# A change to a kernel

A Trainium2 kernel in raw Bass. Each change is traced through the code before it is run; then its result is given, and at the end why.

## The inputs

From the reference program:

~~~python
kernel_name = 'mk_seq_preln_d4_jaxref_r8_a78c78'
~~~

The reference program's inputs, by name, type and shape:

~~~text
L0_attn_x: float32 [16, 256, 128]
L0_attn_Wq: float32 [128, 1024]
L0_attn_Wk: float32 [128, 1024]
L0_attn_Wv: float32 [128, 1024]
L0_attn_Wg: float32 [128, 1024]
L0_attn_Wo: float32 [1024, 128]
L0_attn_w1: float32 [128, 342]
L0_attn_w2: float32 [128, 342]
L0_attn_w3: float32 [342, 128]
L0_attn_g_attn: float32 [128]
L0_attn_g_ffn: float32 [128]
L0_ffn_weight: float32 [128, 128]
L0_ffn_bias: float32 [128]
L1_attn_Wq: float32 [128, 128]
L1_attn_bq: float32 [128]
L1_attn_Wk: float32 [128, 128]
L1_attn_bk: float32 [128]
L1_attn_Wv: float32 [128, 128]
L1_attn_bv: float32 [128]
L1_attn_Wo: float32 [128, 128]
L1_attn_bo: float32 [128]
L1_ffn_wg: float32 [128, 8]
L1_ffn_w1: float32 [8, 128, 512]
L1_ffn_b1: float32 [8, 512]
L1_ffn_w2: float32 [8, 512, 128]
L1_ffn_b2: float32 [8, 128]
L2_attn_Wq: float32 [128, 128]
L2_attn_Wk: float32 [128, 128]
L2_attn_Wv: float32 [128, 128]
L2_attn_Wo: float32 [128, 128]
L2_ffn_ln1_g: float32 [128]
L2_ffn_ln1_b: float32 [128]
L2_ffn_w1: float32 [512, 128]
L2_ffn_b1: float32 [512]
L2_ffn_ln2_g: float32 [512]
L2_ffn_ln2_b: float32 [512]
L2_ffn_w2: float32 [128, 512]
L2_ffn_b2: float32 [128]
L3_attn_ln_gamma: float32 [128]
L3_attn_ln_beta: float32 [128]
L3_attn_W_in: float32 [128, 512]
L3_attn_b_in: float32 [512]
L3_attn_conv_w: float32 [4, 256]
L3_attn_conv_b: float32 [256]
L3_attn_W_x: float32 [256, 96]
L3_attn_W_dt: float32 [64, 256]
L3_attn_b_dt: float32 [256]
L3_attn_A_log: float32 [256, 16]
L3_attn_D: float32 [256]
L3_attn_W_out: float32 [256, 128]
L3_attn_b_out: float32 [128]
L3_ffn_router_w: float32 [128, 8]
L3_ffn_router_b: float32 [8]
L3_ffn_w1: float32 [8, 128, 512]
L3_ffn_b1: float32 [8, 512]
L3_ffn_w2: float32 [8, 512, 128]
L3_ffn_b2: float32 [8, 128]
L3_ffn_ln_g: float32 [128]
L3_ffn_ln_b: float32 [128]
~~~

## The kernel

This version passes the check below. Parts that the changes do not touch are left out, as marked.

~~~python
from contextlib import ExitStack
import concourse.bass as bass
import numpy as np
from concourse import mybir
F32 = mybir.dt.float32
BF16 = mybir.dt.bfloat16
I32 = mybir.dt.int32
U32 = mybir.dt.uint32
ALU = mybir.AluOpType
ACT = mybir.ActivationFunctionType
AXX = mybir.AxisListType.X
ds = bass.ds
P = 128
SEQ = 256
NSEQ = 16
NTILE = NSEQ * SEQ // P
LN_EPS = 1e-5
ROUND = 1.5 * 2.0 ** 23
HEADS, DK, DFF = 16, 64, 342
HP = HEADS // 2
FC, FW = 3, DFF // 3
# ... lines 22 to 52 left out
def constants():
# ... lines 54 to 59 left out
    mid = np.where(same & (loc_t >= half) & (loc_u >= half) & (u <= t), 1.0, 0.0)
# ... lines 61 to 65 left out
    first = both + [from_to(half, P), from_to(blk + half, P)]
# ... lines 67 to 88 left out
    c["part_signs"] = np.concatenate([np.where((r >= n * NS) & (r < 3 * NS), -1.0, 0.0) for n in (1, 2)], 1)
    own = np.where(t <= u, 0.0, -3e38)
    c["causal"] = np.concatenate([own, np.zeros((P, P)), own], 1)
    return {k: np.ascontiguousarray(v if v.dtype == np.int32 else v.astype(np.float32)) for k, v in c.items()}
def seq_cols(s):
# ... lines 94 to 116 stand in the diff
            pool.affine_select(out=g.ident[:, :], in_=g.ident[:, :], compare_op=ALU.not_equal, fill=1.0,
# ... lines 118 to 128 stand in the diff
class Norm:
    def __init__(self, g, sb, sig, eps2=None):
        self.g, self.eps2 = g, eps2
        self.t = sb("norm_t", [P, NTILE])
        self.t2 = sb("norm_t2", [P, NTILE])
        self.sum_ready, self.rs_ready = sig("norm_sum"), sig("norm_rs")
        self.sum2_ready, self.rs2_ready = sig("norm_sum2"), sig("norm_rs2")
        self.both_ready = sig("norm_both")
    def vector(self, dve):
        g = self.g
        var = g.mv[:, :].rearrange("p (t k) -> p t k", k=2)[:, :, 1]
        dve.tensor_scalar(self.t[:, :], var, LN_EPS, None, ALU.add).then_inc(self.sum_ready, 1)
        dve.wait_ge(self.rs_ready, 1)
        if self.eps2 is None:
            return
        dve.tensor_tensor(self.t2[:, :], var, g.rs[:, :], ALU.mult).then_inc(self.sum2_ready, 1)
        dve.wait_ge(self.sum2_ready, 1)
        dve.tensor_tensor(self.t2[:, :], self.t2[:, :], g.rs[:, :], ALU.mult).then_inc(self.sum2_ready, 1)
        dve.wait_ge(self.sum2_ready, 2)
        dve.tensor_scalar(self.t2[:, :], self.t2[:, :], self.eps2, None, ALU.add).then_inc(self.sum2_ready, 1)
        dve.wait_ge(self.rs2_ready, 1)
        dve.tensor_tensor(g.rs12[:, :], g.rs2[:, :], g.rs[:, :], ALU.mult).then_inc(self.both_ready, 1)
        dve.wait_ge(self.both_ready, 1)
    def gpsimd(self, pool):
        g = self.g
        pool.wait_ge(self.sum_ready, 1)
        pool.tensor_tensor(g.rs[:, :], self.t[:, :], g.neg_half[:, 0:NTILE], ALU.pow).then_inc(self.rs_ready, 1)
        if self.eps2 is not None:
            pool.wait_ge(self.sum2_ready, 3)
            pool.tensor_tensor(g.rs2[:, :], self.t2[:, :], g.neg_half[:, 0:NTILE], ALU.pow)\
                .then_inc(self.rs2_ready, 1)
# ... lines 160 to 163 left out
class Finish:
    def __init__(self, g, sb, sig, n=2):
        self.g = g
        self.st = [sb(f"fin_st{u}", [P, 2, 6]) for u in range(n)]
        self.mv = [sb(f"fin_mv{u}", [P, 4]) for u in range(n)]
        self.st_ready, self.mv_ready = sig("fin_st", n), sig("fin_mv", n)
    def vector(self, dve, u, i, s, x_ready):
        g = self.g
        wait_apart(dve, g, x_ready, i + 1)
        for h in range(2):
            ins = dve.bn_stats(self.st[u][:, h, :], g.x[:, ds(s * (2 * P) + h * P, P)])
        ins.then_inc(self.st_ready[u], 1)
        wait_apart(dve, g, self.st_ready[u], i + 1)
        for h in range(2):
            ins = dve.bn_aggr(self.mv[u][:, 2 * h:2 * h + 2], self.st[u][:, h, :])
        ins.then_inc(self.mv_ready[u], 1)
        dve.wait_ge(self.mv_ready[u], i + 1)
        dve.tensor_copy(g.mv[:, ds(s * 4, 4)], self.mv[u][:, :])
def gla(nc, g):
    sb, sig = Space(nc, "gla"), Signals(nc, "gla")
    pb = g.pb
# ... lines 185 to 191 stand in the diff
    vs = [g.e1_w2[:, 4 * k:4 * k + 4, :, :].rearrange("p (a e) c d -> p a (e c d)", a=2) for k in R]
    az = sb("az", [P, 2, HEADS * DK])
    sq = [sb(f"sq{k}", [P, 512]) for k in R]
    tok = {kind: [sb(f"{kind}tok{k}", [P, 2, HEADS * DK]) for k in R] for kind in "qk"}
    ss = sb("ss", [P, 2, 2, HEADS])
    rnk, rnq = sb("rnk", [P, 2, HEADS]), sb("rnq", [P, 2, HEADS])
    NE = P + 4
    KQ = 2
# ... lines 200 to 208 stand in the diff
     ss_ready, bound_ready, rnk_ready, rnq_ready, v_psum, v_ready, ktok_ready, qtok_ready, qs_ready, qk_psum, e_psum, ex_ready,
     mid_ready, qkx_ready, s_psum, sc_ready, o_psum, o_ready, y_psum, y_ready) = [sig(n) for n in names]
    copied = {"k": ktok_ready, "q": qtok_ready}
    def first(s):
        return isinstance(s, int) and s == 0
    def at(s, hp):
        return s * HP + (hp + 1)
    PLAN = {0: ("y", "h"), 1: ("k0", "k1", "k2"), 2: ("k3", "q0", "q1"), 3: ("q2", "q3"), 4: ("z0", "z1"), 5: ("z2", "z3"),
            6: ("v0", "v1"), 7: ("v2", "v3")}
    ORDER = [item for step in range(HP) for item in PLAN[step]]
# ... lines 219 to 229 left out
    def bank_free(s, item):
# ... lines 231 to 238 left out
        kind, c = kind_of(ORDER[i])
# ... lines 240 to 245 left out
    def pe_item(pe, s, k, item):
        if item == "y" and no_result(s):
            return
        PB = bank_of(item)
        for sem, value in bank_free(s, item):
            pe.wait_ge(sem, value)
        kind, c = kind_of(item)
        if kind == "h":
            pe.wait_ge(hn_ready, s + 1)
            for t in range(2):
                ins = pe.transpose(PB[:, t * P:(t + 1) * P], hn[:, t, :], g.ident[:, :])
            ins.then_inc(h_psum, 1)
        elif kind == "y":
            pe_result(pe, s - LAG, 1 - k, PB)
# ... lines 260 to 265 stand in the diff
                      start=True, stop=True).then_inc(psum, 1)
    def pe_result(pe, s, k, PB):
        pe.wait_ge(o_ready, at(s, HP - 1))
        for t in range(2):
            for hp in range(HP):
                ins = pe.matmul(PB[:, t * P:(t + 1) * P], oT[k][:, hp, t * P:(t + 1) * P], g.Wo[:, hp, :],
                                start=(hp == 0), stop=(hp == HP - 1))
        ins.then_inc(y_psum, 1)
    def act_item(act, s, k, item):
        PB = bank_of(item)
# ... lines 276 to 282 stand in the diff
            act.wait_ge(z_psum, s * 4 + (c + 1))
            act.activation(chunk_out(az, c), PB[:, :], ACT.Abs).then_inc(za_ready, 1)
            act.wait_ge(za_ready, s * 4 + (c + 1))
            act.activation(chunk_out(az, c), chunk_out(az, c), ACT.Exp, scale=-1.0).then_inc(ze_ready, 1)
        if item == "z3":
            act.wait_ge(ze_ready, s * 4 + 4)
            act.activation(az[:, :, :], az[:, :, :], ACT.Ln, bias=1.0).then_inc(zl_ready, 1)
        if kind == "k" or kind == "q":
            act.wait_ge(k_psum if kind == "k" else q_psum, s * 4 + (c + 1))
            part = chunk_out(tok[kind][k], c)
            act.activation(part, PB[:, :], ACT.Copy).then_inc(copied[kind], 1)
# ... lines 294 to 296 left out
            act.wait_ge(copied[kind], s * 4 + (c + 1))
            act.activation(sq[c % 2][:, :], part, ACT.Square).then_inc(sq_ready, 1)
    def dve_item(dve, s, k, item):
        if item == "y" and no_result(s):
            return
        PB = bank_of(item)
        kind, c = kind_of(item)
        if kind == "z":
            dve.wait_ge(za_ready, s * 4 + (c + 1))
            dve.tensor_scalar(chunk_out(lna[k], c), PB[:, :], 0.0, None, ALU.min).then_inc(zm_ready, 1)
        if kind == "k" or kind == "q":
            dve.wait_ge(sq_ready, summed_before(s, kind, c) + 1)
            dve.tensor_reduce(ss[:, int(kind == "k"), c // 2, (c % 2) * 8:(c % 2 + 1) * 8],
                              sq[c % 2][:, :].rearrange("p (h d) -> p h d", d=DK), AXX, ALU.add).then_inc(ss_ready, 1)
        if kind == "v":
            if c == 0:
                dve.wait_ge(rnk_ready, s + 1)
            dve.wait_ge(v_psum, s * 4 + (c + 1))
            dve.tensor_tensor(chunk_out(vs[k], c).rearrange("p (h d) -> p h d", d=DK),
                              PB[:, :].rearrange("p (h d) -> p h d", d=DK),
                              rnk[:, c // 2, (c % 2) * 8:(c % 2 + 1) * 8].unsqueeze(2).broadcast_to([P, 8, DK]),
                              ALU.mult).then_inc(v_ready, 1)
        if kind == "y":
            dve_result(dve, s - LAG, PB)
# ... lines 321 to 326 stand in the diff
                              mean_of(g, s * 2 + t), scale_of(g.rs, s * 2 + t), ALU.subtract, ALU.mult)
        normalised(dve, g, hn, s, g.rs12).then_inc(hn_ready, 1)
    def pe_project(pe, s, k, hp):
        ch = slice(hp * P, (hp + 1) * P)
        if hp >= 1 or not first(s):
            pe.wait_ge(mid_ready, at(s, hp - 1))
        if hp == 0:
            pe.wait_ge(ktok_ready, s * 4 + 4)
        pe.wait_ge(qs_ready, at(s, hp))
        for j, kind in enumerate("kq"):
            for t in range(2):
                ins = pe.transpose(QK[:, j * 256 + t * P:j * 256 + (t + 1) * P], tok[kind][k][:, t, ch],
# ... lines 339 to 344 stand in the diff
            ins = pe.matmul(EX[:, t * NE:(t + 1) * NE], lna[k][:, t, ch], g.gate_sums[:, t, :], start=True, stop=True)
        ins.then_inc(e_psum, 1)
    HALVES = [slice(0, 64), slice(64, 128)]
    def pe_scores(pe, s, hp):
        b = hp % 2
        km, qm = [mid[b][:, j * 256:(j + 1) * 256].rearrange("p (t c) -> p t c", t=2) for j in range(KQ)]
# ... lines 351 to 387 left out
    def act_exponentials(act, s, hp):
# ... lines 389 to 393 left out
        act.activation(ex[b][:, 0, :, 0:P], EX[:, 0:2 * NE].rearrange("p (t e) -> p t e", t=2)[:, :, 0:P], ACT.Exp,
                       scale=-1.0).then_inc(ex_ready, 1)
    def act_context(act, s, k, hp):
        act.wait_ge(o_psum, at(s, hp))
# ... lines 398 to 403 stand in the diff
        dve.tensor_tensor(mid[b][:, 0:4 * P].rearrange("p (j t c) -> p j t c", j=KQ, t=2),
                          QK[:, :].rearrange("p (j t c) -> p j t c", j=KQ, t=2), ex[b][:, :, :, 0:P],
                          ALU.mult).then_inc(mid_ready, 1)
        dve.wait_ge(mid_ready, at(s, hp))
        early_k_late_q = mid[b][:, 0:5 * P].rearrange("p (j r) -> p j r", j=KQ)[:, :, 0:256]\
# ... lines 409 to 423 left out
        for step in range(HP):
# ... lines 425 to 432 left out
        for step in range(HP):
# ... lines 434 to 476 left out
    def dve_body(dve, s, k, nxt, step):
# ... lines 478 to 480 left out
        if step == 0 and not (isinstance(nxt, int) and nxt == NSEQ):
            dve_tokens(dve, nxt)
        for n, item in enumerate(items):
            if n == 1 and over(s, step, 1):
                sb_, _, hb = back(s, k, step, 1)
                dve_seen(dve, sb_, hb)
            if isinstance(nxt, int) and nxt == NSEQ and step:
# ... lines 488 to 493 stand in the diff
    def dve_end(dve):
        dve_seen(dve, NSEQ - 1, HP - 1)
        dve_result(dve, NSEQ - 1, bank_of("y"))
    with nc.Block() as block:
        @block.sync
        def _(sp):
# ... lines 500 to 520 stand in the diff
                pool.wait_ge(bound_ready, s * 2 + (2 - j))
                pool.tensor_tensor(out, ss[:, j, :, :], halves(g.neg_half[:, 0:2 * HEADS]), ALU.pow).then_inc(done, 1)
            def scaled_queries(s, k):
                pool.wait_ge(rnq_ready, s + 1)
                for hp in range(HP):
                    rows = tok["q"][k][:, :, hp * P:(hp + 1) * P].rearrange("p t (h d) -> p t h d", d=DK)
                    pool.tensor_tensor(rows, rows, rnq[:, :, 2 * hp:2 * hp + 2].unsqueeze(3).broadcast_to([P, 2, 2, DK]),
                                       ALU.mult).then_inc(qs_ready, 1)
            def log_gates(s, k):
                pool.wait_ge(zl_ready, s + 1)
                pool.wait_ge(zm_ready, s * 4 + 4)
# ... lines 532 to 550 stand in the diff
def swiglu(nc, g):
    sb, sig = Space(nc, "ffn"), Signals(nc, "ffn")
    U = range(2)
    st = [sb(f"st{u}", [P, 2, 6]) for u in U]
    mv = [sb(f"mv{u}", [P, 2, 2]) for u in U]
# ... lines 556 to 558 left out
    hT = [sb(f"hT{u}", [P, SEQ]) for u in U]
# ... lines 560 to 564 left out
    prep, loads = sig("prep"), sig("loads")
# ... lines 566 to 568 left out
    A, B, C = [[g.pb[3 * u + n] for u in U] for n in range(3)]
# ... lines 570 to 584 left out
    def dve_token_square(dve, s, u):
# ... lines 586 to 588 left out
        dve.tensor_tensor(ms[u][:, :], mv[u][:, :, 0], mv[u][:, :, 0], ALU.mult).then_inc(m2_ready, 1)
# ... lines 590 to 594 left out
        for part in (dve_token_stats, dve_token_moments, dve_token_square, dve_token_power):
# ... lines 596 to 602 left out
    def dve_narrow(dve, s, u):
        dve.tensor_tensor(m[u][:, 2, :], e[u][:, 2, :], B[u][0:FW, 256:512], ALU.mult).then_inc(m_ready, 1)
# ... lines 605 to 646 left out
    def pool_rs(pool, s, u):
# ... lines 648 to 650 left out
        pool.tensor_tensor(rr[u][:, :], ms[u][:, :], g.neg_half[:, 0:2], ALU.pow).then_inc(rr_ready, 1)
# ... lines 652 to 658 left out
    def act_tokens(act, s, u):
# ... lines 660 to 662 left out
        act.activation(hT[u][:, :], TR[:, 0:256], ACT.Copy).then_inc(hT_ready, 1)
    def act_silu(act, s, u):
# ... lines 665 to 668 left out
        act.activation(e[u][:, 0:2, :], halves(A[u][0:FW, :]), ACT.Silu).then_inc(silu_ready, 1)
# ... lines 670 to 709 left out
    with nc.Block() as block:
        @block.sync
        def _(sp):
            for dst, src in g.moe_loads:
                sp.dma_start(dst, src).then_inc(loads, 16)
            sp.wait_ge(loads, 16 * len(g.moe_loads))
        @block.vector
        def _(dve):
            dve_tokens(dve, 0, 0)
            for w in (g.w1, g.w2):
                dve.tensor_scalar(w[:, :], w[:, :], g.g_ffn[:, 0:1], None, ALU.mult).then_inc(prep, 1)
# ... lines 721 to 752 left out
        def _(pe):
            pe_tokens(pe, 0, 0)
            pe.wait_ge(prep, 2)
# ... lines 756 to 769 left out
    def step(self, f, apart=None):
# ... lines 771 to 782 left out
        ins = dve.tensor_scalar(out[:, h, :], g.x[:, ds(s * (2 * P) + h * P, P)], mean_of(g, s * 2 + h),
                                scale_of(scale, s * 2 + h), ALU.subtract, ALU.mult)
# ... lines 785 to 817 left out
def mx_linear(nc, g):
    sb, sig = Space(nc, "mx"), Signals(nc, "mx")
    U = range(2)
    fin = Finish(g, sb, sig)
    var = sb("var", [P, NTILE])
# ... lines 823 to 829 left out
    var_ready, rs_ready, nmr_ready = sig("var"), sig("rs"), sig("nmr")
# ... lines 831 to 835 left out
    early = slice(0, 4)
    later = slice(4, NTILE)
    with nc.Block() as block:
        @block.vector
        def _(dve):
            moments = g.mv[:, :].rearrange("p (t k) -> p t k", k=2)
            dve.tensor_scalar(var[:, :], moments[:, :, 1], LN_EPS, None, ALU.add).then_inc(var_ready, 1)
            dve.wait_ge(rs_ready, 1)
# ... lines 844 to 848 left out
            dve.wait_ge(rs_ready, 2)
# ... lines 850 to 852 left out
            x_in = [xn[u][:, :, :].rearrange("p a b -> p (a b)") for u in U]
# ... lines 854 to 871 left out
        def _(pool):
            pool.wait_ge(var_ready, 1)
            for part in (early, later):
                pool.tensor_tensor(g.rs[:, part], var[:, part], g.neg_half[:, part], ALU.pow).then_inc(rs_ready, 1)
        @block.scalar
        def _(act):
# ... lines 878 to 886 left out
            def transposed(i):
                for u in U:
                    act.wait_ge(xT_psum[u], i + 1)
                    act.activation(xT[u][:, :], T[u][:, 0:256], ACT.Copy).then_inc(xT_ready[u], 1)
            def added(i):
                for u in U:
                    s = i * 2 + u
                    act.wait_ge(o_psum[u], i + 1)
                    act.activation(g.x[:, seq_cols(s)], O[u][:, 0:256], ACT.Copy).then_inc(x_ready[u], 1)
# ... lines 896 to 898 left out
            act.activation(wT[:, :], T[0][:, 0:P], ACT.Copy).then_inc(wT_ready, 1)
# ... lines 900 to 936 left out
def causal_attention(nc, g):
    sb, sig = Space(nc, "ca"), Signals(nc, "ca")
    U = range(2)
    QS = float(P) ** -0.5
    var, nmr = sb("var", [P, NTILE]), sb("nmr", [P, NTILE])
# ... lines 942 to 953 left out
    early, later = slice(0, 4), slice(4, NTILE)
# ... lines 955 to 1011 left out
    def act_tokens(act, s, u):
# ... lines 1013 to 1015 left out
        act.activation(xT[u][:, :], XT[:, 0:256], ACT.Copy).then_inc(xT_ready, 1)
# ... lines 1017 to 1029 left out
    def act_weights(act, s, u):
# ... lines 1031 to 1033 left out
        act.activation(pT[u][:, :], PT[:, 0:384], ACT.Copy).then_inc(pT_ready, 1)
    def act_context(act, s, u):
# ... lines 1036 to 1038 left out
        act.activation(cT[u][:, :], CB[:, 0:256], ACT.Copy).then_inc(cT_ready, 1)
# ... lines 1040 to 1128 left out
        step(eng, 0, 0, back=False)
# ... lines 1130 to 1135 left out
    with nc.Block() as block:
        @block.vector
        def _(dve):
            moments = g.mv[:, :].rearrange("p (t k) -> p t k", k=2)
            dve.tensor_scalar(var[:, :], moments[:, :, 1], LN_EPS, None, ALU.add).then_inc(var_ready, 1)
            dve.tensor_scalar(bqs[:, :], g.l1_bq[:, :], QS, None, ALU.mult).then_inc(bq_ready, 1)
            for part, tiles in enumerate((early, later)):
                dve.wait_ge(rs_ready, part + 1)
# ... lines 1144 to 1162 left out
        def _(pool):
            pool.wait_ge(var_ready, 1)
            for tiles in (early, later):
                pool.tensor_tensor(g.rs[:, tiles], var[:, tiles], g.neg_half[:, tiles], ALU.pow).then_inc(rs_ready, 1)
# ... lines 1167 to 1194 left out
E_N, HID = 8, 512
HC = HID // P
GT = 4
# ... lines 1198 to 1205 left out
def router(nc, g, name, w, bias, by_weight, cap, queue):
    sb, sig = Space(nc, name), Signals(nc, name)
    U = range(2)
    var, nmr, bias_p = sb("var", [P, NTILE]), sb("nmr", [P, NTILE]), sb("bias", [P, E_N])
# ... lines 1210 to 1222 left out
    var_ready, rs_ready, nmr_ready, bias_psum, bias_ready = sig("var"), sig("rs"), sig("nmr"), sig("biasp"), sig("bias")
# ... lines 1224 to 1234 left out
    slots_ready, sent = sig("slots"), nc.alloc_semaphore(f"{name}_sent")
# ... lines 1236 to 1241 left out
    base = sb("base", [P, E_N])
# ... lines 1243 to 1252 left out
    def per_tile(ap, tiles=slice(0, NTILE)):
        return ap[:, tiles].unsqueeze(2).broadcast_to([P, tiles.stop - tiles.start, E_N])
    def per_expert(ap, tiles=slice(0, NTILE)):
# ... lines 1256 to 1262 left out
    with nc.Block() as block:
        @block.vector
        def _(dve):
            moments = g.mv[:, :].rearrange("p (t k) -> p t k", k=2)
            dve.tensor_scalar(var[:, :], moments[:, :, 1], LN_EPS, None, ALU.add).then_inc(var_ready, 1)
            for k in range(len(rows) if not by_weight else 0):
                dve.tensor_copy(row_ids(k), g.ids[:, k, :])
            for part, tiles in enumerate(parts):
                dve.wait_ge(rs_ready, part + 1)
# ... lines 1272 to 1282 left out
            m, s1, p1, p2, w1, w2 = b2
# ... lines 1284 to 1592 left out
def experts(nc, g, name, w1, b1, w2, b2, last, cap, queue, results):
    sb, sig = Space(nc, name), Signals(nc, name)
# ... lines 1595 to 1598 left out
    XR, YR = (4, 4) if last else (3, 4)
# ... lines 1600 to 1605 left out
    part, acc = [sb(f"part{b}", [P, GT, P]) for b in B3], [sb(f"acc{b}", [P, GT, P]) for b in B3]
    st, mv = [sb(f"st{b}", [P, GT, 6]) for b in B3], [sb(f"mv{b}", [P, GT, 2]) for b in B3]
    rs, ve, nmr = [[sb(f"{n}{b}", [P, GT]) for b in B3] for n in ("rs", "ve", "nmr")]
    func = ACT.Gelu if last else ACT.Relu
    x_loaded, half_loaded = sig("xl", XR), [sig(f"xh{h}", XR) for h in range(2)]
    sent = [nc.alloc_semaphore(f"{name}_sent{k}") for k in range(YR)]
    t_psum, xT_ready, y_psum, y_ready = sig("tp"), sig("xT"), sig("yp"), sig("y")
    h_psum, h_ready = sig("hp", HC), sig("h", HC)
# ... lines 1614 to 1620 left out
    with nc.Block() as block:
        def cols_of(i):
            return slice(i * GT * P, (i + 1) * GT * P)
        def column(i, j):
            return slice((i * GT + j) * P, (i * GT + j + 1) * P)
# ... lines 1626 to 1707 left out
        def _(act):
# ... lines 1709 to 1715 left out
            def first(i):
                act.wait_ge(back[i % 3], 32 * (i // 3 + 1))
                if i >= 3:
                    act.wait_ge(sum_ready, i - 2)
                for t in range(GT):
                    ins = act.activation(part[i % 3][:, t, :], got[i % 3][0][:, t, :], ACT.Copy,
                                         scale=g.gate[:, 0, i * GT + t:i * GT + t + 1])
                ins.then_inc(part_ready, 1)
# ... lines 1724 to 1860 left out
RH, HD = 16, 8
# ... lines 1862 to 1870 left out
        step = places[1] - places[0] if len(places) > 1 else 1
# ... lines 1872 to 1877 left out
def rope_attention(nc, g):
    sb, sig = Space(nc, "ra"), Signals(nc, "ra")
    var, var_ready, rs_ready = sb("var", [P, NTILE]), sig("var"), sig("rs")
    parts_of_norm = (slice(0, 4), slice(4, NTILE))
    fin = Finish(g, sb, sig, 1)
    SC = float(HD) ** -0.5
    R = range(3)
# ... lines 1885 to 1899 left out
    zeroed = sig("zeroed")
    loads, written, copied = sig("loads"), sig("written"), sig("copied")
# ... lines 1902 to 1913 left out
    def first(s):
        return isinstance(s, int) and s == 0
# ... lines 1916 to 2012 left out
        for step in range(RP):
# ... lines 2014 to 2058 left out
        if isinstance(n, int) and n in (0, 2):
# ... lines 2060 to 2113 left out
        for step in range(RP):
# ... lines 2115 to 2164 left out
        for step in range(RP):
# ... lines 2166 to 2191 left out
    with nc.Block() as block:
        @block.sync
        def _(sp):
            def spread(n, k):
# ... lines 2196 to 2202 left out
                sp.wait_ge(written, n * (16 * len(WRITES)) + 16 * len(WRITES))
                if n >= 3:
                    sp.wait_ge(s_psum, (n - 2) * RH)
                for side, to in ((1, kk[k]), (0, qz[k])):
                    rows = D[side].rearrange("j (r a p) c -> a (j r) p c", a=2, p=RP)
                    for a in range(2):
                        sp.dma_start(to[64 * a:64 * a + KR, :, :], rows[a]).then_inc(copied, 16)
                sp.wait_ge(copied, n * 64 + 64)
            for n in range(NSEQ):
                spread(n, n % 3)
            for dst, src in g.expert_loads:
                sp.dma_start(dst, src).then_inc(loads, 16)
            sp.wait_ge(loads, 16 * len(g.expert_loads))
        @block.vector
        def _(dve):
            moments = g.mv[:, :].rearrange("p (t k) -> p t k", k=2)
            dve.tensor_scalar(var[:, :], moments[:, :, 1], LN_EPS, None, ALU.add).then_inc(var_ready, 1)
            turns(dve, dve_start, dve_body, dve_end)
        @block.gpsimd
        def _(pool):
            pool.wait_ge(var_ready, 1)
            for tiles in parts_of_norm:
                pool.tensor_tensor(g.rs[:, tiles], var[:, tiles], g.neg_half[:, tiles], ALU.pow).then_inc(rs_ready, 1)
# ... lines 2226 to 2247 left out
def ternary_mlp(nc, g):
    sb, sig = Space(nc, "tm"), Signals(nc, "tm")
    U = range(2)
# ... lines 2251 to 2253 left out
    part = sb("part", [P, 2])
    scale = sb("scale", [P, 2])
# ... lines 2256 to 2280 left out
    def dve_norm_inner(dve, part):
        tiles = tiles_of[part]
        mean, var = [g.mv[:, :].rearrange("p (t k) -> p t k", k=2)[:, tiles, j] for j in range(2)]
        dve.wait_ge(rs_ready, part + 1)
        dve.tensor_tensor(t2[:, tiles], var, g.rs[:, tiles], ALU.mult).then_inc(sum2_ready, 1)
# ... lines 2286 to 2289 left out
    def dve_norm_outer(dve, part):
        tiles = tiles_of[part]
        mean = g.mv[:, :].rearrange("p (t k) -> p t k", k=2)[:, tiles, 0]
        dve.wait_ge(rs2_ready, part + 1)
        dve.tensor_tensor(g.rs12[:, tiles], g.rs2[:, tiles], g.rs[:, tiles], ALU.mult).then_inc(rs12_ready, 1)
        dve.wait_ge(rs12_ready, part + 1)
        dve.scalar_tensor_tensor(out=mrs12[:, tiles], in0=mean, scalar=-1.0, in1=g.rs12[:, tiles], op0=ALU.mult,
                                 op1=ALU.mult).then_inc(scales_ready, 1)
    def pool_norm(pool, part):
        tiles = tiles_of[part]
        pool.tensor_tensor(g.rs[:, tiles], t1[:, tiles], g.neg_half[:, tiles], ALU.pow).then_inc(rs_ready, 1)
        pool.wait_ge(sum2_ready, 3 * part + 3)
        pool.tensor_tensor(g.rs2[:, tiles], t2[:, tiles], g.neg_half[:, tiles], ALU.pow).then_inc(rs2_ready, 1)
# ... lines 2303 to 2370 left out
    def act_tokens(act, s, u):
# ... lines 2372 to 2374 left out
        act.activation(xT[u][:, :], XT[:, 0:256], ACT.Copy).then_inc(xT_ready, 1)
# ... lines 2376 to 2396 left out
    def pool_power(pool, s, u):
# ... lines 2398 to 2400 left out
        pool.tensor_tensor(r[u][:, :], m2[u][:, :], g.neg_half[:, 0:2], ALU.pow).then_inc(r_ready, 1)
    def dve_moments(dve, s, u):
# ... lines 2403 to 2412 left out
        dve.tensor_scalar(m2[u][:, :], m2[u][:, :], LN_EPS, None, ALU.add).then_inc(ve_ready, 1)
# ... lines 2414 to 2469 left out
    with nc.Block() as block:
        @block.vector
        def _(dve):
            var = g.mv[:, :].rearrange("p (t k) -> p t k", k=2)[:, :, 1]
            dve.tensor_scalar(t1[:, :], var, LN_EPS, None, ALU.add).then_inc(var_ready, 1)
            w1, w2 = g.l2_w1[:, :], g.l2_w2[:, :, :].rearrange("p c d -> p (c d)")
            dve.tensor_reduce(part[:, 0:1], w1, AXX, ALU.add, apply_absolute_value=True)
            dve.tensor_reduce(part[:, 1:2], w2, AXX, ALU.add, apply_absolute_value=True).then_inc(part_ready, 1)
# ... lines 2478 to 2482 left out
            dve.reciprocal(scale[:, :], unit[:, :]).then_inc(unit_ready, 1)
# ... lines 2484 to 2500 left out
        def _(pool):
            pool.wait_ge(var_ready, 1)
# ... lines 2503 to 2550 left out
def mamba(nc, g):
    sb, sig = Space(nc, "mb"), Signals(nc, "mb")
    st, mv = sb("st", [P, 2, 6]), sb("mv", [P, 4])
    R = range(2)
# ... lines 2555 to 2567 left out
    rs = sb("rs", [P, ND, SEQ])
# ... lines 2569 to 2572 left out
    top, mid = sb("top", [P, SEQ], BF16), sb("mid", [P, SEQ], BF16)
# ... lines 2574 to 2587 left out
    prep, a_ready, bin_psum = sig("prep"), sig("aready"), sig("binp")
    win_ready, taps_ready, cum_ready, bin_ready = sig("win"), sig("taps"), sig("cum"), sig("bin")
    conv_ready = sig("conv")
    sum_ready, rs_ready, sum2_ready, rs2_ready = sig("nsum"), sig("nrs"), sig("nsum2"), sig("nrs2")
    rs12_ready, scales_ready = sig("nrs12"), sig("nscales")
# ... lines 2593 to 2602 left out
    def first(s):
        return isinstance(s, int) and s == 0
    def stats(part):
        tiles = slice(0, 2) if part == 0 else slice(2, NTILE)
        return tiles, g.mv[:, :].rearrange("p (t k) -> p t k", k=2)[:, tiles, :]
    def dve_norm(dve, part):
        tiles, both = stats(part)
        mean, var = both[:, :, 0], both[:, :, 1]
        dve.wait_ge(rs_ready, part + 1)
        dve.tensor_tensor(t2[:, tiles], var, g.rs[:, tiles], ALU.mult).then_inc(sum2_ready, 1)
# ... lines 2613 to 2619 left out
        dve.wait_ge(rs2_ready, part + 1)
        dve.tensor_tensor(g.rs12[:, tiles], g.rs2[:, tiles], g.rs[:, tiles], ALU.mult).then_inc(rs12_ready, 1)
        dve.wait_ge(rs12_ready, part + 1)
        dve.scalar_tensor_tensor(out=mrs12[:, tiles], in0=mean, scalar=-1.0, in1=g.rs12[:, tiles], op0=ALU.mult,
                                 op1=ALU.mult).then_inc(scales_ready, 1)
    def pool_rs(pool, part):
        tiles, _ = stats(part)
        pool.tensor_tensor(g.rs[:, tiles], t1[:, tiles], g.neg_half[:, tiles], ALU.pow).then_inc(rs_ready, 1)
    def pool_rs2(pool, part):
        tiles, _ = stats(part)
        pool.wait_ge(sum2_ready, 3 * part + 3)
        pool.tensor_tensor(g.rs2[:, tiles], t2[:, tiles], g.neg_half[:, tiles], ALU.pow).then_inc(rs2_ready, 1)
# ... lines 2632 to 2664 left out
    def act_prepare(act, s, k, stage):
        if stage == 0:
            act.wait_ge(xT_psum, s + 1)
            act.activation(xT[:, 3:3 + SEQ], TB[:, 0:256], ACT.Copy).then_inc(xT_ready, 1)
        if stage == 1:
            act.wait_ge(ur_psum, s + 1)
            for c in range(ND):
                ins = act.activation(cv[:, c, :], UB[:, c * 256:(c + 1) * 256], ACT.Identity, bias=half_b[:, c:c + 1],
                                     scale=0.5)
# ... lines 2674 to 2687 left out
        if stage == 4:
            act.wait_ge(xd_psum, s + 1)
            act.activation(xd[:, :], TB[:, 256:512], ACT.Copy)
            act.activation(top[:, :], TB[:, 256:512], ACT.Copy).then_inc(xd_ready, 1)
        if stage == 5:
            act.wait_ge(rest_ready, s + 1)
            act.activation(mid[:, :], rest[:, :], ACT.Copy).then_inc(mid_ready, 1)
# ... lines 2695 to 2698 left out
        if stage == 6:
# ... lines 2700 to 2702 left out
            act.activation(az[:, :, :], az[:, :, :], ACT.Exp, scale=-1.0).then_inc(ez_ready, 1)
            act.wait_ge(bT_psum, s + 1)
            act.activation(bT[k][:, :, :], halves(TB[:, 0:256])[:, :, P - NS:P], ACT.Copy).then_inc(bT_ready, 1)
# ... lines 2706 to 2803 left out
    def dve_keep(dve, s):
        dve.wait_ge(mv_ready, s + 1)
        dve.tensor_copy(g.mv[:, ds(s * 4, 4)], mv[:, :]).then_inc(mvs_ready, 1)
# ... lines 2807 to 2965 left out
    with nc.Block() as block:
# ... lines 2967 to 2982 left out
        def _(dve):
            var = g.mv[:, :].rearrange("p (t k) -> p t k", k=2)[:, :, 1]
            dve.tensor_scalar(t1[:, :], var, LN_EPS, None, ALU.add).then_inc(sum_ready, 1)
# ... lines 2986 to 3006 left out
            dve.tensor_scalar(half_b[:, 2:4], bin_[:, 2:4], 0.5, None, ALU.mult).then_inc(prep, 1)
# ... lines 3008 to 3019 left out
            ins.then_inc(prep, 1)
            turns(dve_start, dve_body, dve_end)(dve)
        @block.scalar
        def _(act):
            act.activation(A[:, :, :], g.A_log[:, :, :], ACT.Exp).then_inc(a_ready, 1)
            act.wait_ge(prep, 2)
            turns(act_start, act_body, act_end)(act)
        @block.tensor
        def _(pe):
# ... lines 3029 to 3032 left out
            pe.wait_ge(prep, 2)
# ... lines 3034 to 3041 left out
def program(nc, ins, consts, out):
    g = Globals()
    ctx = ExitStack()
    with ctx:
        def sb(name, shape, dt=F32):
            return ctx.enter_context(nc.sbuf_tensor(name, shape, dt))
# ... lines 3048 to 3052 left out
        g.mv = sb("mv", [P, NTILE * 2])
        g.rs, g.rs2, g.rs12 = sb("rs", [P, NTILE]), sb("rs2", [P, NTILE]), sb("rs12", [P, NTILE])
        g.ident, g.neg_half, g.ones = sb("ident", [P, P]), sb("neg_half", [P, NTILE]), sb("ones", [P, P])
        g.scrap, g.waits, g.pool = sb("scrap", [P, 64]), 0, nc.gpsimd
        g.zeros, g.xT, g.gate = sb("zeros", [P, NTILE]), sb("rows_or_y", [P, NTILE * ROW]), sb("gate", [P, 2, NTILE])
        def dram(name, rows, cols):
            return nc.dram_tensor(name, (rows, cols), F32, kind="Internal").ap()
        g.queue1, g.rows3 = dram("queue1", E_N * CAP1 + RESULTS, ROW), dram("rows3", TOKENS, P)
# ... lines 3061 to 3068 stand in the diff
            return t
        def whole(t):
            return t[tuple([slice(None)] * len(t.shape))]
        def column(name, v):
            n = v.shape[0]
            return weight(name, v.rearrange("(p k) -> p k", k=1), [n, 1])
        def row(name, v):
# ... lines 3076 to 3098 stand in the diff
                                              for n in ("Wq", "Wk", "Wv", "Wo"))
        g.l1_bq, g.l1_bk = column("l1_bq", ins["L1_attn_bq"]), column("l1_bk", ins["L1_attn_bk"])
        g.l1_bv = row("l1_bv", ins["L1_attn_bv"])
        def spread(name, v):
            return weight(name, v.rearrange("(a n) -> a n", a=1).broadcast_to([P, v.shape[0]]), [P, v.shape[0]])
        g.l1_bo = spread("l1_bo", ins["L1_attn_bo"])
        def expert_weights(name, w1, b1, w2, b2):
# ... lines 3106 to 3111 left out
        g.moe_loads, g.loads = g.loads[-4:], g.loads[:-4]
# ... lines 3113 to 3170 left out
    arrays, ins, consts = {}, {}, {}
# ... lines 3172 to 3174 left out
        ins[name] = nc.dram_tensor(f"in_{name}", a.shape, mybir.dt.from_np(a.dtype), kind="ExternalInput").ap()
# ... lines 3176 to 3182 left out
~~~

## The check

Each version is built for the chip and then run in the instruction-level simulator with its race detector on. The run must end, and the outputs must be finite and agree with the reference within bounds. A version can fail by a data race, a semaphore race, a deadlock, NaN or inf, wrong values, a read of memory that it has not written, or a refusal by the build. The simulator fills memory that was never written with NaN and refuses most reads of bytes that still belong to an earlier tile. The race detector takes semaphore waits and drains, with what follows from them, as order. Queue order serves between TensorE's matmuls and transposes, except in the row-tile case below; on another engine it does not order a compute instruction's write after an earlier compute instruction's read, whatever the distance. It also counts as data races, when nothing orders them, two engines on one PSUM bank and 32-partition quadrant, reads included; two matmuls from different row tiles of one tiling mode into one bank and quadrant; and two Pool instructions in which different Q7 cores both read or both write the same 16 partitions, the cores being counted from each operand's start partition. A wait on an engine's compute instruction covers its earlier compute instructions. Most reads of SBUF or PSUM bytes last written under another tensor's name are refused, padding included.

## Change 1, to the kernel above

~~~diff
--- before.py
+++ after.py
@@ -94,23 +94,33 @@
     return ds(s * (2 * P), 2 * P)
 def halves(ap):
     return ap.rearrange("p (a b) -> p a b", a=2)
+EARLY = 8
 def load(nc, g):
-    g.loaded = nc.alloc_semaphore("loaded")
+    g.x_loaded = [nc.alloc_semaphore(f"x_loaded{n}") for n in range(2)]
+    g.w_loaded = {kind: nc.alloc_semaphore(f"w_loaded_{kind}") for kind in "kqzv"}
+    g.small_loaded = nc.alloc_semaphore("small_loaded")
     sig = Signals(nc, "load")
     sb = Space(nc, "load")
-    st = sb("st", [P, NTILE, 6])
+    st = sb("st", [P, EARLY, 6])
     stats = sig("stats")
     aggr = sig("aggr")
     made = sig("made")
+    xs = g.x[:, :].rearrange("p (t d) -> p t d", d=P)
     with nc.Block() as block:
         @block.sync
         def _(sp):
-            for dst, src in g.first:
-                sp.dma_start(dst, src).then_inc(g.loaded, 16)
+            sp.dma_start(xs[:, 0:EARLY, :], g.x_in[:, 0:EARLY, :]).then_inc(g.x_loaded[0], 16)
+            for kind in "kq":
+                sp.dma_start(*g.w_loads[kind]).then_inc(g.w_loaded[kind], 16)
+            for dst, src in g.small_loads:
+                sp.dma_start(dst, src).then_inc(g.small_loaded, 16)
+            for kind in "zv":
+                sp.dma_start(*g.w_loads[kind]).then_inc(g.w_loaded[kind], 16)
+            sp.dma_start(xs[:, EARLY:NTILE, :], g.x_in[:, EARLY:NTILE, :]).then_inc(g.x_loaded[1], 16)
         @block.gpsimd
         def _(pool):
+            pool.memset(g.neg_half[:, :], -0.5)
             pool.memset(g.ident[:, :], 0.0).then_inc(made, 1)
-            pool.memset(g.neg_half[:, :], -0.5)
             pool.memset(g.ones[:, :], 1.0)
             pool.memset(g.zeros[:, :], 0.0)
             pool.wait_ge(made, 1)
@@ -118,11 +128,11 @@
                                base=0, pattern=[[-1, P]], channel_multiplier=1).then_inc(made, 1)
         @block.vector
         def _(dve):
-            dve.wait_ge(g.loaded, 16 * len(g.first))
-            for t in range(NTILE):
+            dve.wait_ge(g.x_loaded[0], 16)
+            for t in range(EARLY):
                 dve.bn_stats(st[:, t, :], g.x[:, t * P:(t + 1) * P]).then_inc(stats, 1)
-            dve.wait_ge(stats, NTILE)
-            for t in range(NTILE):
+            dve.wait_ge(stats, EARLY)
+            for t in range(EARLY):
                 dve.bn_aggr(g.mv[:, 2 * t:2 * t + 2], st[:, t, :]).then_inc(aggr, 1)
     sb.close()
     sig.close()
@@ -185,7 +195,10 @@
     QK, PREP, EX, OB = pb[0], (pb[1], pb[2], pb[7]), pb[3], pb[6]
     SC = g.banks[:, 4:6, 0:3 * P]
     R = range(2)
-    norm = Norm(g, sb, sig, eps2=1e-6)
+    early, late = slice(0, EARLY), slice(EARLY, NTILE)
+    norm_t = sb("norm_t", [P, NTILE])
+    stats, aggr = sig("stats"), sig("aggr")
+    var_ready, rs_ready, var2_ready, rs2_ready, rs12_ready = (sig(n) for n in ("var", "rs", "var2", "rs2", "rs12"))
     hn = sb("hn", [P, 2, P])
     hT = [sb(f"hT{k}", [P, SEQ]) for k in R]
     lna = [g.e1_w1[:, 4 * k:4 * k + 4, :].rearrange("p (a e) h -> p a (e h)", a=2) for k in R]
@@ -200,9 +213,10 @@
     ex = [sb(f"ex{k}", [P, KQ, 2, NE]) for k in R]
     mid = [sb(f"mid{k}", [P, 6 * P]) for k in R]
     f64, f128 = [sb(f"f64{k}", [P, KQ, 2, 64]) for k in R], [sb(f"f128{k}", [P, KQ, P]) for k in R]
+    st = mid[1][:, 0:NTILE * 6].rearrange("p (t k) -> p t k", k=6)
     sT = [sb(f"sT{k}", [P, 2, 3 * P]) for k in R]
     oT = [sb(f"oT{k}", [P, HP, SEQ]) for k in R]
-    prep, zeroed, later_loaded = sig("prep"), sig("zeroed"), sig("loads")
+    cleared, zeroed, later_loaded = sig("cleared"), sig("zeroed"), sig("loads")
     names = ["hn", "hp", "h", "zp", "zm", "za", "ze", "zl", "lna", "kp", "qp", "sq", "ss", "bound", "rnk", "rnq", "vp", "v",
              "ktok", "qtok", "qs", "qkp", "ep", "ex", "mid", "qkx", "sp", "sc", "op", "o", "yp", "y"]
     (hn_ready, h_psum, h_ready, z_psum, zm_ready, za_ready, ze_ready, zl_ready, lna_ready, k_psum, q_psum, sq_ready,
@@ -260,6 +274,8 @@
         else:
             if item == "k0":
                 pe.wait_ge(h_ready, s + 1)
+            if first(s) and c == 0:
+                pe.wait_ge(g.w_loaded[kind], 16)
             w = {"z": g.Wg, "k": g.Wk, "q": g.Wq, "v": g.Wv}[kind]
             psum = {"z": z_psum, "k": k_psum, "q": q_psum, "v": v_psum}[kind]
             pe.matmul(PB[:, :], hT[k][:, (c // 2) * P:(c // 2 + 1) * P], w[:, (c % 2) * 512:(c % 2 + 1) * 512],
@@ -276,7 +292,9 @@
         kind, c = kind_of(item)
         if kind == "h":
             act.wait_ge(h_psum, s + 1)
-            act.activation(hT[k][:, :], PB[:, 0:256], ACT.Copy).then_inc(h_ready, 1)
+            if first(s):
+                act.wait_ge(g.small_loaded, 16 * len(g.small_loads))
+            act.activation(hT[k][:, :], PB[:, 0:256], ACT.Copy, scale=g.g_attn[:, 0:1]).then_inc(h_ready, 1)
         if kind == "z":
             if c == 0 and not first(s):
                 act.wait_ge(lna_ready, at(s - 1, HP - 1))
@@ -321,6 +339,35 @@
     def dve_result(dve, s, PB):
         dve.wait_ge(y_psum, s + 1)
         dve.tensor_tensor(g.y[:, seq_cols(s)], PB[:, 0:256], g.y[:, seq_cols(s)], ALU.add).then_inc(y_ready, 1)
+    var = g.mv[:, :].rearrange("p (t k) -> p t k", k=2)[:, :, 1]
+    def dve_statistics(dve, n):
+        tiles = range(EARLY + 4 * n, EARLY + 4 * n + 4)
+        if n == 0:
+            dve.wait_ge(g.x_loaded[1], 16)
+        for t in tiles:
+            dve.bn_stats(st[:, t, :], g.x[:, t * P:(t + 1) * P]).then_inc(stats, 1)
+        dve.wait_ge(stats, 4 * n + 4)
+        for t in tiles:
+            dve.bn_aggr(g.mv[:, 2 * t:2 * t + 2], st[:, t, :]).then_inc(aggr, 1)
+    def dve_norm_start(dve, part, turn):
+        dve.tensor_scalar(norm_t[:, part], var[:, part], LN_EPS, None, ALU.add).then_inc(var_ready, 1)
+    def dve_norm_second(dve, part, turn):
+        dve.wait_ge(rs_ready, turn + 1)
+        dve.tensor_tensor(norm_t[:, part], var[:, part], g.rs[:, part], ALU.mult).then_inc(var2_ready, 1)
+        dve.wait_ge(var2_ready, 3 * turn + 1)
+        dve.tensor_tensor(norm_t[:, part], norm_t[:, part], g.rs[:, part], ALU.mult).then_inc(var2_ready, 1)
+        dve.wait_ge(var2_ready, 3 * turn + 2)
+        dve.tensor_scalar(norm_t[:, part], norm_t[:, part], 1e-6, None, ALU.add).then_inc(var2_ready, 1)
+    def dve_norm_end(dve, part, turn):
+        dve.wait_ge(rs2_ready, turn + 1)
+        dve.tensor_tensor(g.rs12[:, part], g.rs2[:, part], g.rs[:, part], ALU.mult).then_inc(rs12_ready, 1)
+        dve.wait_ge(rs12_ready, turn + 1)
+    def pool_norm_first(pool, part, turn):
+        pool.wait_ge(var_ready, turn + 1)
+        pool.tensor_tensor(g.rs[:, part], norm_t[:, part], g.neg_half[:, part], ALU.pow).then_inc(rs_ready, 1)
+    def pool_norm_second(pool, part, turn):
+        pool.wait_ge(var2_ready, 3 * turn + 3)
+        pool.tensor_tensor(g.rs2[:, part], norm_t[:, part], g.neg_half[:, part], ALU.pow).then_inc(rs2_ready, 1)
     def dve_tokens(dve, s):
         for t in range(2):
             dve.tensor_scalar(g.y[:, ds(s * (2 * P) + t * P, P)], g.x[:, ds(s * (2 * P) + t * P, P)],
@@ -339,6 +386,8 @@
                                    g.ident[:, :])
         ins.then_inc(qk_psum, 1)
         pe.wait_ge(lna_ready, at(s, hp))
+        if first(s) and hp == 0:
+            pe.wait_ge(cleared, 1)
         if hp >= 1 or not first(s):
             pe.wait_ge(ex_ready, at(s, hp - 1))
         for t in range(2):
@@ -398,6 +447,8 @@
         act.activation(oT[k][:, hp, :], context_bank(hp), ACT.Copy).then_inc(o_ready, 1)
     def dve_factors(dve, s, hp):
         b = hp % 2
+        if first(s) and hp < 2:
+            dve.wait_ge(zeroed, 2 * hp + 2)
         dve.wait_ge(qk_psum, at(s, hp))
         dve.wait_ge(ex_ready, at(s, hp))
         edge = ex[b][:, 1, :, P:NE]
@@ -488,6 +539,15 @@
                 dve_result(dve, NSEQ - 2, bank_of("y"))
             else:
                 dve_item(dve, nxt, 1 - k, item)
+        if s is None and 1 <= step <= 6:
+            dve_statistics(dve, step - 1)
+        if s is None and step == 7:
+            dve.wait_ge(aggr, NTILE - EARLY)
+            dve_norm_start(dve, late, 1)
+        if first(s) and step == 5:
+            dve_norm_second(dve, late, 1)
+        if isinstance(s, int) and s == 1 and step == 5:
+            dve_norm_end(dve, late, 1)
         if len(items) < 2 and over(s, step, 1):
             sb_, _, hb = back(s, k, step, 1)
             dve_seen(dve, sb_, hb)
@@ -500,21 +560,21 @@
             for dst, src in g.loads:
                 sp.dma_start(dst, src).then_inc(later_loaded, 16)
             sp.wait_ge(later_loaded, 16 * len(g.loads))
+            sp.wait_ge(g.small_loaded, 16 * len(g.small_loads))
         @block.vector
         def _(dve):
-            norm.vector(dve)
-            for w in (g.Wq, g.Wk, g.Wv, g.Wg):
-                dve.tensor_scalar(w[:, :], w[:, :], g.g_attn[:, 0:1], None, ALU.mult).then_inc(prep, 1)
-            dve.memset(SC, 0.0)
-            for b in R:
-                dve.memset(mid[b][:, 4 * P:6 * P], 0.0)
-                ins = dve.memset(sT[b][:, :, :].rearrange("p h c -> p (h c)"), 0.0)
-            ins.then_inc(zeroed, 1)
-            dve.wait_ge(zeroed, 1)
+            dve_norm_start(dve, early, 0)
+            dve.memset(SC, 0.0).then_inc(cleared, 1)
+            dve_norm_second(dve, early, 0)
+            dve_norm_end(dve, early, 0)
             in_steps(dve, dve_body, dve_end)
         @block.gpsimd
         def _(pool):
-            norm.gpsimd(pool)
+            pool_norm_first(pool, early, 0)
+            pool_norm_second(pool, early, 0)
+            for b in R:
+                pool.memset(mid[b][:, 4 * P:6 * P], 0.0).then_inc(zeroed, 1)
+                pool.memset(sT[b][:, :, :].rearrange("p h c -> p (h c)"), 0.0).then_inc(zeroed, 1)
             def scales(s, j, out, done):
                 wait_apart(pool, g, ss_ready, s * 8 + (8 - 4 * j))
                 pool.tensor_scalar(ss[:, j, :, :], ss[:, j, :, :], 1e-24, None, ALU.max).then_inc(bound_ready, 1)
@@ -532,19 +592,23 @@
                 for hp in range(HP):
                     ch = slice(hp * P, (hp + 1) * P)
                     pool.tensor_tensor(lna[k][:, :, ch], lna[k][:, :, ch], az[:, :, ch], ALU.subtract).then_inc(lna_ready, 1)
-            with pool.Fori(0, NSEQ // 2) as i:
+            def sequence(s, k):
+                scales(s, 1, rnk[:, :, :], rnk_ready)
+                scales(s, 0, rnq[:, :, :], rnq_ready)
+                scaled_queries(s, k)
+                log_gates(s, k)
+            sequence(0, 0)
+            pool_norm_first(pool, late, 1)
+            sequence(1, 1)
+            pool_norm_second(pool, late, 1)
+            with pool.Fori(0, NSEQ // 2 - 1) as i:
                 for k in R:
-                    scales(i * 2 + k, 1, rnk[:, :, :], rnk_ready)
-                    scales(i * 2 + k, 0, rnq[:, :, :], rnq_ready)
-                    scaled_queries(i * 2 + k, k)
-                    log_gates(i * 2 + k, k)
+                    sequence(i * 2 + (2 + k), k)
         @block.scalar
         def _(act):
             in_steps(act, act_body, act_end)
         @block.tensor
         def _(pe):
-            pe.wait_ge(prep, 4)
-            pe.wait_ge(zeroed, 1)
             in_steps(pe, pe_body, pe_end)
     sb.close()
     sig.close()
@@ -3061,8 +3125,8 @@
         g.source, g.target = sb("source", [P, SLOTS], U32), sb("target", [P, SLOTS], U32)
         g.results1, g.results3 = dram("results1", RESULTS + E_N * CAP1, P), dram("results3", RESULTS + E_N * CAP3, P)
         g.y = g.xT
-        g.loads = [(g.x[:, :].rearrange("p (t d) -> p t d", d=P),
-                    ins["L0_attn_x"].rearrange("b (h p) d -> p (b h) d", p=P))]
+        g.x_in = ins["L0_attn_x"].rearrange("b (h p) d -> p (b h) d", p=P)
+        g.loads = []
         def weight(name, src, shape, dt=F32):
             t = sb(name, shape, dt)
             g.loads.append((t[tuple([slice(None)] * len(shape))], src))
@@ -3076,23 +3140,24 @@
             return weight(name, v.rearrange("(a n) -> a n", a=1), [1, v.shape[0]])
         def const(name, dt=F32):
             return weight("c_" + name, consts[name], list(consts[name].shape), dt)
+        g.Wk = weight("Wk", ins["L0_attn_Wk"], [P, HEADS * DK])
+        g.Wq = weight("Wq", ins["L0_attn_Wq"], [P, HEADS * DK])
+        g.Wg = weight("Wg", ins["L0_attn_Wg"], [P, HEADS * DK])
+        g.Wv = weight("Wv", ins["L0_attn_Wv"], [P, HEADS * DK])
+        g.w_loads, g.loads = dict(zip("kqzv", g.loads)), []
+        g.g_attn = column("g_attn", ins["L0_attn_g_attn"])
         g.gate_sums, g.seen = const("gate_sums"), const("seen", I32)
+        g.Wo = weight("Wo", ins["L0_attn_Wo"].rearrange("(c p) n -> p c n", p=P), [P, HP, P])
+        g.small_loads, g.loads = g.loads, []
+        g.w1 = weight("w1", ins["L0_attn_w1"], [P, DFF])
+        g.w2 = weight("w2", ins["L0_attn_w2"], [P, DFF])
+        g.w3 = weight("w3", ins["L0_attn_w3"].rearrange("(c p) n -> p c n", p=FW), [FW, FC, P])
+        g.g_ffn = column("g_ffn", ins["L0_attn_g_ffn"])
         g.same_expert = const("same_expert")
         g.causal, g.upto, g.expert_order = const("causal"), const("upto"), const("expert_order")
         g.part_sum, g.part_signs = const("part_sum"), const("part_signs")
         g.rope, g.max_rows = const("rope"), const("max_rows")
-        g.Wq = weight("Wq", ins["L0_attn_Wq"], [P, HEADS * DK])
-        g.Wk = weight("Wk", ins["L0_attn_Wk"], [P, HEADS * DK])
-        g.Wv = weight("Wv", ins["L0_attn_Wv"], [P, HEADS * DK])
-        g.Wg = weight("Wg", ins["L0_attn_Wg"], [P, HEADS * DK])
-        g.Wo = weight("Wo", ins["L0_attn_Wo"].rearrange("(c p) n -> p c n", p=P), [P, HP, P])
-        g.w1 = weight("w1", ins["L0_attn_w1"], [P, DFF])
-        g.w2 = weight("w2", ins["L0_attn_w2"], [P, DFF])
-        g.w3 = weight("w3", ins["L0_attn_w3"].rearrange("(c p) n -> p c n", p=FW), [FW, FC, P])
-        g.g_attn = column("g_attn", ins["L0_attn_g_attn"])
-        g.g_ffn = column("g_ffn", ins["L0_attn_g_ffn"])
         g.ids, g.iota = const("ids"), const("iota")
-        g.first, g.loads = g.loads, []
         g.mx_w = weight("mx_w", ins["L0_ffn_weight"], [P, P])
         g.mx_b = row("mx_b", ins["L0_ffn_bias"])
         g.l1_Wq, g.l1_Wk, g.l1_Wv, g.l1_Wo = (weight("l1_" + n, ins["L1_attn_" + n], [P, P])
~~~

### Trace

1. The hunks in order.
 - `load`: `g.loaded` becomes `x_loaded[0..1]`, `w_loaded` for k, q, z, v, and `small_loaded`. `st` shrinks to 8 tiles, and the Pool memsets are reordered.
 - gla setup: `Norm` goes. `norm_t`, seven semaphores and `st` as a view of `mid[1][:, 0:192]` arrive, and `cleared` replaces `prep`.
 - `pe_item`: weight waits. `act_item`: `hT` scaled by `g_attn`.
 - New functions for statistics and for the two-part norm.
 - `pe_project` waits for `cleared`; `dve_factors` waits for `zeroed`.
 - `dve_body`: statistics at s None, steps 1 to 6; late norm at s None step 7, s=0 step 5 and s=1 step 5.
 - Blocks: sync waits for `small_loaded`; DVE keeps only the SC memset; Pool clears `mid` and `sT`, and its loop is peeled by two; PE loses two waits.
 - `program`: load lists reordered.

2. Load lists. `g.loads` starts empty. Wk, Wq, Wg, Wv are appended, and `dict(zip("kqzv", g.loads))` gives k=Wk, q=Wq, z=Wg, v=Wv. That matches `{"z": g.Wg, "k": g.Wk, "q": g.Wq, "v": g.Wv}`. The small list is g_attn, gate_sums, seen, Wo, so its target is 64. w1, w2, w3, g_ffn and the remaining constants join `g.loads`, issued and fully awaited by sync in gla. `g.moe_loads` takes the last four entries, so additions at the front do not move it.

3. Could the split DMAs be read early? x tiles 0 to 7 are awaited by `dve.wait_ge(g.x_loaded[0], 16)`, one DMA per semaphore. Tiles 8 to 31 are awaited at `n == 0` in `dve_statistics`, before their first `bn_stats`. Weights: PE waits for `g.w_loaded[kind]` at c == 0 with s=0, and each kind starts with c=0 in `PLAN`. The four small DMAs share one semaphore, but only the full 64 is awaited. The Trainium skill page on DMA warns against intermediate values of a shared semaphore; none is used. Closed.

4. Do gate_sums, seen and Wo have a wait for their readers? ACT waits for 64 before writing `hT` for s=0, then increments `h_ready`. PE waits for `h_ready` at k0, and so stands after all small loads when it reads gate_sums and Wo. DVE waits for results of ACT and PE that derive from `hT` before `dve_seen`. Closed by `act.wait_ge(g.small_loaded, ...)`.

5. Is the scaling equivalent? Formerly row d of each weight was multiplied by g_attn[d]. `hT` has feature d on its partitions, and `scale=g.g_attn[:, 0:1]` multiplies partition d. All four projections take `hT[k]`. ACTIVATE computes func(scale * in + bias) with a [P,1] scale; `experts` already passes a column scale with Copy. The values agree up to rounding.

6. Early norm. DVE writes `norm_t[:, 0:8]` (var_ready 1). Pool waits 1, writes rs (rs_ready 1). DVE waits 1, then overwrites `norm_t`, so Pool's read is finished. var2_ready goes 1, 2, 3 with waits at 1 and 2 between the dependent operations. Pool waits 3, writes rs2. DVE waits rs2_ready 1, writes rs12, waits 1. `neg_half` was written in the earlier block, as the removed Norm also required.

7. Late statistics. n runs 0 to 5 at steps 1 to 6: tiles 8–11, 12–15, up to 28–31. stats reaches 4, 8, ..., 24, each awaited by `4 * n + 4`. aggr reaches 24, which is `NTILE - EARLY`. `st` columns used are 48 to 191 of `mid[1]`. Could the first real write to `mid[1]` overtake a `bn_aggr` read? VectorE order would not suffice for the detector, but `dve.wait_ge(aggr, NTILE - EARLY)` at step 7 precedes the s=0, hp=1 write. Pool's memset covers columns 512 to 767, disjoint from `st`. The tensor name is the same, so no stale-name read arises.

8. Late norm counts. var_ready becomes 2 at None step 7. Pool waits 2 after `sequence(0, 0)` and brings rs_ready to 2. DVE at s=0 step 5 waits 2, then takes var2_ready 4, 5, 6 with waits at 4 and 5. Pool waits 6 after `sequence(1, 1)`, rs2_ready 2. DVE at s=1 step 5 waits 2 and then rs12_ready 2. No value can be met by another increment, since early and late are serial on DVE.

9. Can that order deadlock? `sequence(0, 0)` needs k, q and z items of sequence 0, all done by None step 5. From Pool, the DVE v0 at step 6 needs only rnk_ready 1, given early in the sequence. `sequence(1, 1)` needs z3 of sequence 1, which DVE does before `dve_norm_second` in the same step 5. At s=1 the v0 item of sequence 2 is step 6, after `dve_norm_end`, and Pool runs `pool_norm_second` before `sequence(2)`. No cycle.

10. Is late rs12 written before its reader? Tiles 8 and 9 belong to sequence 4, whose tokens run at s=3 step 0, after s=1 step 5. This needs s=1 to be passed as a Python int; the lines of `in_steps` are left out. If s=1 were a loop value, rs12 for tiles 8 on would be unwritten. The printed lines show only that 0 and NSEQ are handled as ints, and `no_result` tests small s too. This stays open; it carries the main risk.

11. Clearing. `SC` is banks 4 and 5, columns 0 to 383. DVE clears them, `cleared` 1. PE waits for it in `pe_project` at s=0, hp=0, ahead of the scores. PREP, EX, QK and OB are banks 1, 2, 7, 3, 0, 6, so projections of sequence 0 do not meet the DVE memset. DVE reads SC after PE's score semaphore, which follows that wait.

12. `zeroed`: mid0 is 1, sT0 is 2, mid1 is 3, sT1 is 4. DVE waits 2 at hp=0 and 4 at hp=1, before `dve_factors` touches `mid[b]`; its later work on `sT[b]` and PE's reads come after. At hp=1 Pool has no remaining clear. The memsets come before `sequence(0, 0)`, so DVE's wait is met.

13. Removed PE waits: `prep` guarded the scaled weights, which no longer exist; `zeroed` is replaced by steps 11 and 12. Pool's peeled loop covers 0, 1, then i=0..6 with 2+k: 2, 3, up to 14, 15. All 16 are covered once. `wait_apart` is emitted more times on Pool; its body is left out.

14. Space: `norm_t2` (128 bytes) goes, and load's `st` shrinks. Nothing grows on SBUF. The count of new semaphores is small, though the total is not visible.

15. Forecast. No printed line yields a race, a wrong count or a cycle. The riskiest new access is `st` inside `mid[1]`, closed by the wait for `aggr` 24. The remaining doubt is whether `in_steps` traces s=1 as an int. A pass is expected.

Verdict before the run: it passes the check (chance of passing: 77 in 100).

### Result

The version passed the check. It also gave the right result on a Trainium2 chip.

## Why change 1 passed

A near version was refused by the build:

~~~text
AssertionError: ran out of SBUF while allocating tensor gla_oT1 (dt.float32[128, 8, 256]); need 8192B, have 7936B (base=221408, top=229344)
  line 3245, in kernel: program(nc, ins, consts, out)
  line 3213, in program: layer(nc, g)
  line 218, in gla: oT = [sb(f"oT{k}", [P, HP, SEQ]) for k in R]
  line 50, in __call__: return self.ctx.enter_context(self.nc.sbuf_tensor(f"{self.layer}_{name}", shape, dt))
~~~

From that version to this one:

~~~diff
--- before.py
+++ after.py
@@ -198,5 +198,4 @@
     early, late = slice(0, EARLY), slice(EARLY, NTILE)
     norm_t = sb("norm_t", [P, NTILE])
-    st = sb("st", [P, NTILE, 6])
     stats, aggr = sig("stats"), sig("aggr")
     var_ready, rs_ready, var2_ready, rs2_ready, rs12_ready = (sig(n) for n in ("var", "rs", "var2", "rs2", "rs12"))
@@ -215,4 +214,5 @@
     mid = [sb(f"mid{k}", [P, 6 * P]) for k in R]
     f64, f128 = [sb(f"f64{k}", [P, KQ, 2, 64]) for k in R], [sb(f"f128{k}", [P, KQ, P]) for k in R]
+    st = mid[1][:, 0:NTILE * 6].rearrange("p (t k) -> p t k", k=6)
     sT = [sb(f"sT{k}", [P, 2, 3 * P]) for k in R]
     oT = [sb(f"oT{k}", [P, HP, SEQ]) for k in R]
~~~

The tightest place is the space in `gla`. The message gives `gla_oT1` a need of 8192 bytes per partition with 7936 left, a shortfall of 256.

The near version differs only in `st = sb("st", [P, NTILE, 6])`, which takes 32 × 6 × 4 = 768 bytes. Here `st = mid[1][:, 0:NTILE * 6]` takes none. Without the 768 bytes, the message's base 221408 becomes 220640. The tensor then ends at 228832, 512 bytes below the top of 229344.

The rule comes from the message: each tensor must fit under the allocator's top. 768 new bytes did not fit, although dropping `norm_t2` gives back 128.

The view makes `mid[1]` serve two uses. The late statistics touch columns 48 to 191, and Pool's clear touches 512 to 767. Before DVE's hp=1 product goes into `mid[1]`, `dve.wait_ge(aggr, NTILE - EARLY)` waits for all 24 `bn_aggr` reads. The view also has to be made after `mid`, as it is. The space is shown by the refused build. What would happen without the `aggr` wait was not run.

The trace in hindsight. The forecast was right. Step 7 decided it with the disjoint columns and the wait for 24, and step 14 rightly found no growth. Step 14 did not connect the shared `st` with the room that `oT` needs, and formed no total.

No step's numbers are false. Step 10's "`no_result` tests small s too" is a guess: that function's body is not printed. Its doubt about s=1 rested on the left-out `in_steps`. The pass settles that the late norm is ready before it is read. Steps 12 and 13 also leaned on left-out lines, for the later users of `sT` and for `wait_apart`; the pass settles those for the checker.

To carry over. When a change adds a scratch tensor to a layer near the SBUF top, count its bytes per partition. If it is instead laid over another tensor, check that the columns are disjoint from concurrent writes and that a wait covers the last scratch read before the owner's first write.
